# Rescheduling of the next image pair's projections and bf16 splits, and of the score tiles of rounds 6, 10 and 14

A Trainium2 kernel in raw Bass, reviewed for correctness before it was run.

## The reference

~~~python
import numpy as np
import jax
import jax.numpy as jnp
def _softmax(x, axis=-1):
    return jax.nn.softmax(x, axis=axis)
def _gelu(x):
    return jax.nn.gelu(x, approximate=True)
def _silu(x):
    return jax.nn.silu(x)
def _sigmoid(x):
    return jax.nn.sigmoid(x)
def _layernorm(x, axis=-1, eps=1e-05):
    m = jnp.mean(x, axis=axis, keepdims=True)
    v = jnp.var(x, axis=axis, keepdims=True)
    return (x - m) / jnp.sqrt(v + eps)
def _scatter_add(tgt, idx, src, axis=0):
    return tgt.at[idx].add(src)
def _segment_sum(src, seg, n):
    return jax.ops.segment_sum(src, seg, n)
kernel_name = 'mk_conv_seq_d4_conv_nhwc512_r4_7338f1'
def setup_inputs(seed: int=0):
    np.random.seed(seed)
    _w = jnp.asarray
    def _rec_inputs():
        import jax
        import jax.numpy as jnp
        _gk = jax.random.key(seed)
        x = -0.0002928 + 1 * jax.random.normal(jax.random.fold_in(_gk, 1), (8, 32, 32, 128), jnp.float32)
        return x
    x = _rec_inputs()
    def _L0_conv_setup():
        import jax, jax.numpy as jnp
        import numpy as np
        NUM_HEADS = 8
        NUM_GROUPS = 16
        EPS = 1e-05
        def _group_norm(x, scale, bias):
            B, H, W, C = x.shape
            g = NUM_GROUPS
            xg = x.reshape(B, H, W, g, C // g)
            mean = jnp.mean(xg, axis=(1, 2, 4), keepdims=True)
            var = jnp.var(xg, axis=(1, 2, 4), keepdims=True)
            xn = (xg - mean) * jax.lax.rsqrt(var + EPS)
            xn = xn.reshape(B, H, W, C)
            return xn * scale + bias
        key = jax.random.key(seed)
        k1, k2, k3 = jax.random.split(key, 3)
        B, H, W, C = (8, 32, 32, 128)
        x = jax.random.normal(k1, (B, H, W, C), dtype=jnp.float32)
        gn_scale = jnp.ones((C,), dtype=jnp.float32)
        gn_bias = jnp.zeros((C,), dtype=jnp.float32)
        w_qkv = jax.random.normal(k2, (C, 3 * C), dtype=jnp.float32) * C ** (-0.5)
        w_out = jax.random.normal(k3, (C, C), dtype=jnp.float32) * C ** (-0.5)
        b_out = jnp.zeros((C,), dtype=jnp.float32)
        return {'x': x, 'gn_scale': gn_scale, 'gn_bias': gn_bias, 'w_qkv': w_qkv, 'w_out': w_out, 'b_out': b_out}
    _L0_conv_all = _L0_conv_setup()
    _L0_conv_in = {k: v for k, v in _L0_conv_all.items() if k in ('gn_scale', 'gn_bias', 'w_qkv', 'w_out', 'b_out')}
    del _L0_conv_all
    def _L1_conv_setup():
        import jax, jax.numpy as jnp
        import numpy as np
        GROUPS = 32
        EPS = 1e-05
        NUM_HEADS = 8
        HEAD_DIM = 16
        CHANNELS = 128
        def group_norm(x, scale, bias):
            b, h, w, c = x.shape
            xg = x.reshape(b, h, w, GROUPS, c // GROUPS)
            mean = jnp.mean(xg, axis=(1, 2, 4), keepdims=True)
            var = jnp.var(xg, axis=(1, 2, 4), keepdims=True)
            xg = (xg - mean) * jax.lax.rsqrt(var + EPS)
            return xg.reshape(b, h, w, c) * scale + bias
        key = jax.random.key(seed)
        ks = jax.random.split(key, 8)
        b, hs, ws, c = (8, 32, 32, CHANNELS)
        inner = NUM_HEADS * HEAD_DIM
        return {'x': jax.random.normal(ks[0], (b, hs, ws, c), dtype=jnp.float32), 't': jax.random.normal(ks[1], (b,), dtype=jnp.float32), 'gn_scale': jnp.ones((c,), dtype=jnp.float32), 'gn_bias': jnp.zeros((c,), dtype=jnp.float32), 'w_qkv': jax.random.normal(ks[2], (c, 3 * inner), dtype=jnp.float32) * 0.02, 'b_qkv': jnp.zeros((3 * inner,), dtype=jnp.float32), 'w_out': jax.random.normal(ks[3], (inner, c), dtype=jnp.float32) * 0.02, 'b_out': jnp.zeros((c,), dtype=jnp.float32)}
    _L1_conv_all = _L1_conv_setup()
    _L1_conv_in = {k: v for k, v in _L1_conv_all.items() if k in ('t', 'gn_scale', 'gn_bias', 'w_qkv', 'b_qkv', 'w_out', 'b_out')}
    del _L1_conv_all
    def _L2_conv_setup():
        import jax, jax.numpy as jnp
        import numpy as np
        B, H, W, C = (4, 16, 16, 128)
        LN_EPS = 0.001
        key = jax.random.key(seed)
        ks = jax.random.split(key, 10)
        s = 1.0 / np.sqrt(C)
        return {'x': jax.random.normal(ks[0], (B, H, W, C), dtype=jnp.float32), 'ln_g': jnp.ones((C,), jnp.float32), 'ln_b': jnp.zeros((C,), jnp.float32), 'Wq': jax.random.normal(ks[1], (C, C), jnp.float32) * s, 'bq': jnp.zeros((C,), jnp.float32), 'Wk': jax.random.normal(ks[2], (C, C), jnp.float32) * s, 'bk': jnp.zeros((C,), jnp.float32), 'Wv': jax.random.normal(ks[3], (C, C), jnp.float32) * s, 'bv': jnp.zeros((C,), jnp.float32), 'Wp': jax.random.normal(ks[4], (C, C), jnp.float32) * s, 'bp': jnp.zeros((C,), jnp.float32)}
    _L2_conv_all = _L2_conv_setup()
    _L2_conv_in = {k: v for k, v in _L2_conv_all.items() if k in ('ln_g', 'ln_b', 'Wq', 'bq', 'Wk', 'bk', 'Wv', 'bv', 'Wp', 'bp')}
    del _L2_conv_all
    def _L3_conv_setup():
        import jax, jax.numpy as jnp
        import numpy as np
        GROUPS = 32
        EPS = 1e-05
        def _group_norm(x, gamma, beta):
            B, H, W, C = x.shape
            xg = x.reshape(B, H, W, GROUPS, C // GROUPS)
            mean = jnp.mean(xg, axis=(1, 2, 4), keepdims=True)
            var = jnp.var(xg, axis=(1, 2, 4), keepdims=True)
            xg = (xg - mean) * jax.lax.rsqrt(var + EPS)
            return xg.reshape(B, H, W, C) * gamma + beta
        key = jax.random.key(seed)
        ks = jax.random.split(key, 10)
        B, H, W, C = (2, 16, 16, 128)
        s = 1.0 / np.sqrt(C)
        return {'x': jax.random.normal(ks[0], (B, H, W, C), dtype=jnp.float32), 'gamma': jnp.ones((C,), jnp.float32), 'beta': jnp.zeros((C,), jnp.float32), 'wq': jax.random.normal(ks[1], (C, C), jnp.float32) * s, 'bq': jnp.zeros((C,), jnp.float32), 'wk': jax.random.normal(ks[2], (C, C), jnp.float32) * s, 'bk': jnp.zeros((C,), jnp.float32), 'wv': jax.random.normal(ks[3], (C, C), jnp.float32) * s, 'bv': jnp.zeros((C,), jnp.float32), 'wp': jax.random.normal(ks[4], (C, C), jnp.float32) * s, 'bp': jnp.zeros((C,), jnp.float32)}
    _L3_conv_all = _L3_conv_setup()
    _L3_conv_in = {k: v for k, v in _L3_conv_all.items() if k in ('gamma', 'beta', 'wq', 'bq', 'wk', 'bk', 'wv', 'bv', 'wp', 'bp')}
    del _L3_conv_all
    return {'x': x, 'L0_conv_gn_scale': _L0_conv_in['gn_scale'], 'L0_conv_gn_bias': _L0_conv_in['gn_bias'], 'L0_conv_w_qkv': _L0_conv_in['w_qkv'], 'L0_conv_w_out': _L0_conv_in['w_out'], 'L0_conv_b_out': _L0_conv_in['b_out'], 'L1_conv_t': _L1_conv_in['t'], 'L1_conv_gn_scale': _L1_conv_in['gn_scale'], 'L1_conv_gn_bias': _L1_conv_in['gn_bias'], 'L1_conv_w_qkv': _L1_conv_in['w_qkv'], 'L1_conv_b_qkv': _L1_conv_in['b_qkv'], 'L1_conv_w_out': _L1_conv_in['w_out'], 'L1_conv_b_out': _L1_conv_in['b_out'], 'L2_conv_ln_g': _L2_conv_in['ln_g'], 'L2_conv_ln_b': _L2_conv_in['ln_b'], 'L2_conv_Wq': _L2_conv_in['Wq'], 'L2_conv_bq': _L2_conv_in['bq'], 'L2_conv_Wk': _L2_conv_in['Wk'], 'L2_conv_bk': _L2_conv_in['bk'], 'L2_conv_Wv': _L2_conv_in['Wv'], 'L2_conv_bv': _L2_conv_in['bv'], 'L2_conv_Wp': _L2_conv_in['Wp'], 'L2_conv_bp': _L2_conv_in['bp'], 'L3_conv_gamma': _L3_conv_in['gamma'], 'L3_conv_beta': _L3_conv_in['beta'], 'L3_conv_wq': _L3_conv_in['wq'], 'L3_conv_bq': _L3_conv_in['bq'], 'L3_conv_wk': _L3_conv_in['wk'], 'L3_conv_bk': _L3_conv_in['bk'], 'L3_conv_wv': _L3_conv_in['wv'], 'L3_conv_bv': _L3_conv_in['bv'], 'L3_conv_wp': _L3_conv_in['wp'], 'L3_conv_bp': _L3_conv_in['bp']}
def reference(x, L0_conv_gn_scale, L0_conv_gn_bias, L0_conv_w_qkv, L0_conv_w_out, L0_conv_b_out, L1_conv_t, L1_conv_gn_scale, L1_conv_gn_bias, L1_conv_w_qkv, L1_conv_b_qkv, L1_conv_w_out, L1_conv_b_out, L2_conv_ln_g, L2_conv_ln_b, L2_conv_Wq, L2_conv_bq, L2_conv_Wk, L2_conv_bk, L2_conv_Wv, L2_conv_bv, L2_conv_Wp, L2_conv_bp, L3_conv_gamma, L3_conv_beta, L3_conv_wq, L3_conv_bq, L3_conv_wk, L3_conv_bk, L3_conv_wv, L3_conv_bv, L3_conv_wp, L3_conv_bp):
    import jax
    import jax.numpy as jnp
    def _L0_conv_ref(x, gn_scale, gn_bias, w_qkv, w_out, b_out):
        import jax, jax.numpy as jnp
        import numpy as np
        NUM_HEADS = 8
        NUM_GROUPS = 16
        EPS = 1e-05
        def _group_norm(x, scale, bias):
            B, H, W, C = x.shape
            g = NUM_GROUPS
            xg = x.reshape(B, H, W, g, C // g)
            mean = jnp.mean(xg, axis=(1, 2, 4), keepdims=True)
            var = jnp.var(xg, axis=(1, 2, 4), keepdims=True)
            xn = (xg - mean) * jax.lax.rsqrt(var + EPS)
            xn = xn.reshape(B, H, W, C)
            return xn * scale + bias
        B, H, W, C = x.shape
        n = NUM_HEADS
        hd = C // n
        skip = x
        xn = _group_norm(x, gn_scale, gn_bias)
        qkv = jnp.einsum('bhwc,cd->bhwd', xn, w_qkv)
        qkv = qkv.reshape(B, H * W, n, 3 * hd)
        qkv = qkv.transpose(0, 2, 3, 1).reshape(B * n, 3 * hd, H * W)
        q, k, v = jnp.split(qkv, 3, axis=1)
        scores = jnp.einsum('bcq,bck->bqk', q, k) * hd ** (-0.5)
        scores = jax.nn.softmax(scores, axis=-1)
        o = jnp.einsum('bqk,bck->bqc', scores, v)
        o = o.reshape(B, n, H * W, hd).transpose(0, 2, 1, 3).reshape(B, H, W, C)
        out = jnp.einsum('bhwc,cd->bhwd', o, w_out) + b_out
        return out + skip
    def _L1_conv_ref(x, t, gn_scale, gn_bias, w_qkv, b_qkv, w_out, b_out):
        import jax, jax.numpy as jnp
        import numpy as np
        GROUPS = 32
        EPS = 1e-05
        NUM_HEADS = 8
        HEAD_DIM = 16
        CHANNELS = 128
        def group_norm(x, scale, bias):
            b, h, w, c = x.shape
            xg = x.reshape(b, h, w, GROUPS, c // GROUPS)
            mean = jnp.mean(xg, axis=(1, 2, 4), keepdims=True)
            var = jnp.var(xg, axis=(1, 2, 4), keepdims=True)
            xg = (xg - mean) * jax.lax.rsqrt(var + EPS)
            return xg.reshape(b, h, w, c) * scale + bias
        b, hs, ws, c = x.shape
        xn = group_norm(x, gn_scale, gn_bias)
        x_flat = xn.reshape(b, hs * ws, c)
        qkv = x_flat @ w_qkv + b_qkv
        qkv = qkv.reshape(b, hs * ws, NUM_HEADS, 3 * HEAD_DIM)
        q, k, v = jnp.split(qkv, 3, axis=-1)
        q = q / jnp.sqrt(jnp.float32(HEAD_DIM))
        q = q.transpose(0, 2, 1, 3)
        k = k.transpose(0, 2, 1, 3)
        v = v.transpose(0, 2, 1, 3)
        attn = jax.nn.softmax(jnp.einsum('bhqd,bhkd->bhqk', q, k), axis=-1)
        out = jnp.einsum('bhqk,bhkd->bhqd', attn, v)
        out = out.transpose(0, 2, 1, 3).reshape(b, hs * ws, NUM_HEADS * HEAD_DIM)
        h = out @ w_out + b_out
        h = h.reshape(b, hs, ws, c)
        return xn + h
    def _L2_conv_ref(x, ln_g, ln_b, Wq, bq, Wk, bk, Wv, bv, Wp, bp):
        import jax, jax.numpy as jnp
        import numpy as np
        B, H, W, C = (4, 16, 16, 128)
        LN_EPS = 0.001
        b, h_, w_, c = x.shape
        n = h_ * w_
        mu = jnp.mean(x, axis=-1, keepdims=True)
        var = jnp.var(x, axis=-1, keepdims=True)
        hn = (x - mu) * jax.lax.rsqrt(var + LN_EPS) * ln_g + ln_b
        hf = hn.reshape(b, n, c)
        q = hf @ Wq + bq
        k = hf @ Wk + bk
        v = hf @ Wv + bv
        scale = 1.0 / jnp.sqrt(jnp.asarray(c, x.dtype))
        scores = jnp.einsum('bqc,bkc->bqk', q, k) * scale
        attn = jax.nn.softmax(scores, axis=-1)
        o = jnp.einsum('bqk,bkc->bqc', attn, v)
        o = o @ Wp + bp
        return x + o.reshape(b, h_, w_, c)
    def _L3_conv_ref(x, gamma, beta, wq, bq, wk, bk, wv, bv, wp, bp):
        import jax, jax.numpy as jnp
        import numpy as np
        GROUPS = 32
        EPS = 1e-05
        def _group_norm(x, gamma, beta):
            B, H, W, C = x.shape
            xg = x.reshape(B, H, W, GROUPS, C // GROUPS)
            mean = jnp.mean(xg, axis=(1, 2, 4), keepdims=True)
            var = jnp.var(xg, axis=(1, 2, 4), keepdims=True)
            xg = (xg - mean) * jax.lax.rsqrt(var + EPS)
            return xg.reshape(B, H, W, C) * gamma + beta
        B, H, W, C = x.shape
        h_ = _group_norm(x, gamma, beta)
        q = jnp.einsum('bhwc,cd->bhwd', h_, wq) + bq
        k = jnp.einsum('bhwc,cd->bhwd', h_, wk) + bk
        v = jnp.einsum('bhwc,cd->bhwd', h_, wv) + bv
        q = q.reshape(B, H * W, C)
        k = k.reshape(B, H * W, C)
        v = v.reshape(B, H * W, C)
        scale = C ** (-0.5)
        attn = jax.nn.softmax(jnp.einsum('bqc,bkc->bqk', q, k) * scale, axis=-1)
        out = jnp.einsum('bqk,bkc->bqc', attn, v).reshape(B, H, W, C)
        proj = jnp.einsum('bhwc,cd->bhwd', out, wp) + bp
        return x + proj
    def _gn(v, G=32, eps=1e-05):
        B_, H_, W_, C_ = v.shape
        g = v.reshape(B_, H_, W_, G, C_ // G)
        m = jnp.mean(g, axis=(1, 2, 4), keepdims=True)
        s = jnp.var(g, axis=(1, 2, 4), keepdims=True)
        return ((g - m) / jnp.sqrt(s + eps)).reshape(v.shape)
    def _ln_c(v, eps=1e-06):
        m = jnp.mean(v, axis=-1, keepdims=True)
        s = jnp.var(v, axis=-1, keepdims=True)
        return (v - m) / jnp.sqrt(s + eps)
    def _ln_t(v, eps=1e-05):
        m = jnp.mean(v, axis=-1, keepdims=True)
        s = jnp.var(v, axis=-1, keepdims=True)
        return (v - m) / jnp.sqrt(s + eps)
    def _to_tokens(v):
        B_, H_, W_, C_ = v.shape
        return v.reshape(B_, H_ * W_, C_)
    def _from_tokens(t, like):
        return t.reshape(like.shape)
    x = _L0_conv_ref(x, L0_conv_gn_scale, L0_conv_gn_bias, L0_conv_w_qkv, L0_conv_w_out, L0_conv_b_out)
    x = _L1_conv_ref(x, L1_conv_t, L1_conv_gn_scale, L1_conv_gn_bias, L1_conv_w_qkv, L1_conv_b_qkv, L1_conv_w_out, L1_conv_b_out)
    x = _L2_conv_ref(x, L2_conv_ln_g, L2_conv_ln_b, L2_conv_Wq, L2_conv_bq, L2_conv_Wk, L2_conv_bk, L2_conv_Wv, L2_conv_bv, L2_conv_Wp, L2_conv_bp)
    x = _L3_conv_ref(x, L3_conv_gamma, L3_conv_beta, L3_conv_wq, L3_conv_bq, L3_conv_wk, L3_conv_bk, L3_conv_wv, L3_conv_bv, L3_conv_wp, L3_conv_bp)
    return x
_drawn_inputs = setup_inputs
def setup_inputs(seed=0):
    import zlib
    import numpy as np
    out = dict(_drawn_inputs(seed))
    spreads = {'L0_conv_gn_scale': (1.0, 0.2),
     'L0_conv_gn_bias': (0.0, 0.1),
     'L0_conv_b_out': (0.0, 0.1),
     'L1_conv_gn_scale': (1.0, 0.2),
     'L1_conv_gn_bias': (0.0, 0.1),
     'L1_conv_b_qkv': (0.0, 0.1),
     'L1_conv_b_out': (0.0, 0.1),
     'L2_conv_ln_g': (1.0, 0.2),
     'L2_conv_ln_b': (0.0, 0.1),
     'L2_conv_bq': (0.0, 0.774),
     'L2_conv_bk': (0.0, 0.8),
     'L2_conv_bv': (0.0, 0.1),
     'L2_conv_bp': (0.0, 0.1),
     'L3_conv_gamma': (1.0, 0.2),
     'L3_conv_beta': (0.0, 0.1),
     'L3_conv_bq': (0.0, 0.794),
     'L3_conv_bk': (0.0, 0.8),
     'L3_conv_bv': (0.0, 0.1),
     'L3_conv_bp': (0.0, 0.1)}
    factors = {'L1_conv_w_qkv': 3.841}
    for name, (base, spread) in spreads.items():
        noise = np.random.default_rng([zlib.crc32(name.encode()), seed]).standard_normal(out[name].shape)
        drawn = base * np.exp(spread * noise) if base else spread * noise
        out[name] = jnp.asarray(drawn.astype(out[name].dtype))
    for name, factor in factors.items():
        out[name] = (out[name] * factor).astype(out[name].dtype)
    return out
~~~

## The kernel before

This version passed the check below.

Parts that the change does not touch are left out, as marked.

~~~python
from contextlib import ExitStack
import numpy as np
import concourse.bass as bass
from concourse import mybir
P = 128
IMAGES, TOKENS, CHANNELS = 8, 1024, 128
PAIR = 2
STAGES = 8
NEXT = STAGES
HEAD_STAGES = 4
HEADS, HD = 8, 16
GROUP = 4
KT = TOKENS // P
HALF = TOKENS // 2
QT = KT // 2
ROUNDS = 4 * HEAD_STAGES
SLOTS = KT * ROUNDS
FULL_TILES = KT * (STAGES - HEAD_STAGES)
TILES = GROUP * KT
AHEAD = 3
FIRST_ROUNDS = 2
PROB_RING = 3
WORK_BANKS = 3
HEAD_SCALE = float(HD) ** -0.5
FULL_SCALE = float(CHANNELS) ** -0.5
GN_EPS, LN_EPS = 1e-5, 1e-3
Q_PART = [0, 0, 0, 1, 1, 2]
K_PART = [0, 1, 2, 0, 1, 0]
STACK = HD * len(Q_PART)
SHIFT = 2
TWO_ONES = float(np.uint32(0x3F803F80).view(np.float32))
F32, BF16 = mybir.dt.float32, mybir.dt.bfloat16
ALU = mybir.AluOpType
ACT = mybir.ActivationFunctionType
AX_X = mybir.AxisListType.X
GN_STEPS, LN_STEPS = 8, 4
LN_STAGES = [4, 5]
NO_BANK = ("stats", "apply", "lnstats", "lnapply", "second_k0", "second_k1", "second_q0", "second_q1")
TAKEN_BY_ACT = ("in", "turn", "back", "q", "k", "v", "turned")
def layer_of(s):
    return s % STAGES // 2
def projections(s):
    return [(n, s) for n in ("k0", "k1", "q0", "q1", "v0", "v1")]
def seconds(s):
    return [("second_" + n, s) for n, _ in projections(s)[:4]]
def head_chunks(then):
    at = {}
    def put(slot, *names):
        at.setdefault(slot, []).extend(names)
    put(2, ("in0", 1))
    put(3, ("in1", 1))
    for s in range(HEAD_STAGES):
        a = 4 * KT * s
        if s >= 1:
            put(a - 4, ("out0", s - 1))
            put(a + 4, ("out1", s - 1))
        if s + 1 < HEAD_STAGES:
            for i, n in enumerate(("stats", "gn1", "gn2", "apply")):
                put(a + 5 + i, (n, s + 1))
            for i, n in enumerate(seconds(s + 1)):
                put(a + 10 + i, n)
        else:
            for i, n in zip((5, 6, 8, 10, 12, 13),
                            ("turn0", "turn1", "lnstats", "lnapply", "back0", "back1")):
                put(a + i, (n, s + 1))
            if then:
                for i, n in zip((21, 22, 24, 26, 28, 30), ("in0", "in1", "stats", "gn1", "gn2", "apply")):
                    put(a + i, (n, NEXT))
        for i, n in enumerate(projections(s + 1)):
            put(a + (9 if s + 1 < HEAD_STAGES else 14) + i, n)
    for r in range(FIRST_ROUNDS, ROUNDS):
        put(KT * (r - 1) + 5, ("shift", r))
    return at
def full_chunks(then):
    at = {}
    def put(s, t, *names):
        at.setdefault((s, t), []).extend(names)
    for s in range(HEAD_STAGES, STAGES):
        n = s + 1
        if s == HEAD_STAGES:
            put(s, -1, ("out0", s - 1))
            put(s, -0.5, ("out1", s - 1))
            put(s, 1, ("turn0", n), ("turn1", n))
            put(s, 1.5, ("lnstats", n))
            put(s, 2.5, ("lnapply", n))
            put(s, 3, ("back0", n))
            put(s, 3.5, ("back1", n))
        else:
            put(s, 0, ("out0", s - 1))
            put(s, 3, ("out1", s - 1))
            if n < STAGES:
                put(s, 3.5, ("stats", n))
                put(s, 4, ("gn1", n))
                put(s, 4.5, ("gn2", n))
                put(s, 4.5, ("apply", n))
        if n < STAGES:
            for c, t in zip(projections(n), (5.5, 5.5, 5.5, 5.5, 6.5, 7.5)):
                put(s, t, c)
    if then:
        for c, t in zip(projections(NEXT), (-1, -1, -0.5, -0.5, 0, 0.5)):
            put(HEAD_STAGES, t, c)
        for c, t in zip(seconds(NEXT), (0, 0, 0.5, 0.5)):
            put(HEAD_STAGES, t, c)
    put(STAGES - 1, 4.5, ("turned0", STAGES - 2))
    put(STAGES - 1, 5, ("turned1", STAGES - 2))
    return at
def tile_slots():
    at = {}
    for r in range(FIRST_ROUNDS, ROUNDS):
        for n in range(TILES):
            slot = KT * (r - 1) - AHEAD
            slot = slot + n // GROUP if r > FIRST_ROUNDS else (slot + KT) * n // TILES
            at.setdefault(slot, []).append((r, n))
    return at
class Plan:
    FIRST = [("in0", NEXT), ("in1", NEXT), ("stats", NEXT), ("gn1", NEXT), ("gn2", NEXT),
             ("apply", NEXT), *projections(NEXT), *seconds(NEXT)]
    def __init__(self, main, then):
        self.main, self.then = main, then
        self.heads, self.fulls, self.tiles = head_chunks(then), full_chunks(then), tile_slots()
        self.order = []
        if main:
            for slot in range(SLOTS):
                self.order += self.slot(slot)
            self.full_order = self.one_head()
            self.order += self.full_order
        else:
            self.order += [("chunk", c) for c in self.FIRST]
            for r in self.next_rounds():
                self.order += [("tile", (r, n)) for n in range(TILES)]
                self.order.append(("chunk", ("shift", r)))
        self.stages = (list(range(1, STAGES)) if main else [])
        if then:
            self.stages.insert(HEAD_STAGES, NEXT)
        self.gn_stages = [s for s in self.stages if s not in LN_STAGES]
        self.head_stages = [s for s in self.stages if s < HEAD_STAGES or s == NEXT]
        self.rounds = (list(range(FIRST_ROUNDS, ROUNDS)) if main else []) + self.next_rounds()
        self.bank, self.before, self.use, self.takes, held, n = {}, {}, {}, {}, {}, 0
        for item in self.order:
            kind, key = item
            if kind == "chunk" and key[0] in NO_BANK or kind not in ("chunk", "tile", "turn"):
                continue
            bank = n % WORK_BANKS
            n += 1
            self.bank[item], self.before[item] = bank, held.get(bank)
            held[bank] = item
            if kind == "chunk":
                self.use[key] = len(self.use)
                self.takes[key] = sum(self.taker(c) == self.taker(key) for c in self.takes)
    def taker(self, chunk):
        return "act" if chunk[0].rstrip("01") in TAKEN_BY_ACT else "dve"
    def next_rounds(self):
        return [ROUNDS + r for r in range(FIRST_ROUNDS)] if self.then else []
    def slot(self, slot):
        tiles = [("tile", t) for t in self.tiles.get(slot, [])]
        chunks = [("chunk", c) for c in self.heads.get(slot, [])]
        return [("pair", 2 * slot), *tiles[0:2], ("pair", 2 * slot + 1), *tiles[2:3],
                ("values", slot - 1), *tiles[3:], *chunks]
    def one_head(self):
        first = [[("chunk", c) for c in self.fulls.get((HEAD_STAGES, t), [])] for t in (-1, -0.5)]
        order = [("values", SLOTS - 1), ("outputs", ROUNDS - 1), ("scores", 0), ("scores", 1),
                 *first[0], ("back", ROUNDS - 1), ("norm", 0), *first[1]]
        tiles = []
        for r in self.next_rounds():
            tiles += [("tile", (r, n)) for n in range(TILES)]
            tiles.append(("chunk", ("shift", r)))
        if self.then:
            tiles.insert(TILES + 3, tiles.pop(TILES))
        tiles_from, tiles_to = 5, FULL_TILES - 2
        def take(n):
            taken = tiles[:n]
            del tiles[:n]
            return taken
        for n in range(FULL_TILES):
            s, t = HEAD_STAGES + n // KT, n % KT
            share = -(-len(tiles) // (tiles_to - n)) if tiles_from <= n < tiles_to else 0
            order += [("turn", (n, 0)), ("turn", (n, 1))]
            if n + 1 < FULL_TILES:
                order.append(("norm", n + 1))
            order += take(share // 4)
            if n + 2 < FULL_TILES:
                order.append(("scores", n + 2))
            order += [("chunk", c) for c in self.fulls.get((s, t), [])]
            if t >= QT:
                steps = [(s, 0, 2 * (t - QT) + k) for k in range(2)]
            elif s > HEAD_STAGES:
                steps = [(s - 1, 1, k) for k in range(3 * t, min(3 * t + 3, KT))]
            else:
                steps = []
            left = share - share // 4
            for i, step in enumerate(steps):
                order += [("value", step), *take(left // 3)]
            order += [("chunk", c) for c in self.fulls.get((s, t + 0.5), [])]
            if steps:
                order += take(left - len(steps) * (left // 3))
        s = STAGES - 1
        for k in range(KT):
            order.append(("value", (s, 1, k)))
            if k in (1, 4):
                order.append(("chunk", ("out0" if k == 1 else "turned0", s)))
        return order + [("chunk", ("out1", s)), ("chunk", ("turned1", s))]
    def tile_ordinal(self, r, n):
        return TILES * self.rounds.index(r) + n
def attention_blocks(nc, x, weights, vectors, averages, out):
    with ExitStack() as ctx:
        def sb(name, shape, dt=F32):
            return ctx.enter_context(nc.sbuf_tensor(name, shape, dt))
        def psum(name, shape, dt=F32):
            return ctx.enter_context(nc.psum_tensor(name, shape, dt))
        loop_sems = []
        def sem(name):
            s = ctx.enter_context(nc.semaphore(name))
            loop_sems.append(s)
            return s
        w = sb("w", [P, weights.shape[1]])
        vec = sb("vec", [P, vectors.shape[1]])
        qbias = sb("qbias", [P, 4])
        obias = sb("obias", [P, 4])
        avg = sb("avg", [P, 3 * P])
        minus_half = sb("minus_half", [P, KT])
        xin = sb("xin", [P, PAIR, KT, CHANNELS])
        x_next = sb("x_next", [P, TOKENS])
        xT = sb("xT", [P, PAIR, TOKENS])
        hT = sb("hT", [P, PAIR, TOKENS])
        xtok = sb("xtok", [P, KT, CHANNELS])
        q32 = sb("q32", [P, PAIR, TOKENS])
        k32 = sb("k32", [P, PAIR, TOKENS])
        q_parts = sb("q_parts", [P, 3, 2, HALF], BF16)
        k_parts = sb("k_parts", [P, 3, 2, HALF], BF16)
        rest = sb("rest", [P, 2, HALF])
        q_stack = sb("q_stack", [P, PAIR * HEADS * TOKENS], BF16)
        k_stack = sb("k_stack", [P, PAIR * HEADS * TOKENS], BF16)
        v_heads = sb("v_heads", [P, PAIR, KT, HEADS, 2 * HD])
        v_full = sb("v_full", [P, PAIR, KT, CHANNELS])
        probs = sb("probs", [P, PROB_RING, GROUP, HALF])
        o_turn = sb("o_turn", [P, 2, HALF // 32, 32])
        o_scale = sb("o_scale", [P, 2, HALF // 32, 32])
        o_inv = sb("o_inv", [P, 2, HALF // 32])
        oT = sb("oT", [P, 2, TOKENS])
        part_max = sb("part_max", [P, 2, TILES])
        neg_max = sb("neg_max", [P, 2, TILES // 2])
        shift_parts = sb("shift_parts", [TILES // 2, 2, P], BF16)
        stats = sb("stats", [P, KT, nc.vector.BN_STATS_DIM])
        mv = sb("mv", [P, KT, 2])
        gmean = sb("gmean", [P, 1])
        dev = sb("dev", [P, 1])
        var_in = sb("var_in", [P, 1])
        var_eps = sb("var_eps", [P, KT])
        rstd = sb("rstd", [P, KT])
        gscale = sb("gscale", [P, 1])
        gshift = sb("gshift", [P, 2])
        neg_max1 = sb("neg_max1", [P, 4])
        sum1 = sb("sum1", [P, 4])
        inv1 = sb("inv1", [P, 4])
        qs = q_stack[:, :].rearrange("p (i a h t) -> p i a h t", i=PAIR, a=2, h=HEADS)
        ks = k_stack[:, :].rearrange("p (i a h t) -> p i a h t", i=PAIR, a=2, h=HEADS)
        p_full = probs[:, 0, :, :].rearrange("p (n a) k -> p n (a k)", n=2)
        pT_full = [q_stack[:, HEADS * TOKENS:].bitcast(F32).rearrange("p (k q) -> p k q", k=QT),
                   probs[:, 1:3, :, :].rearrange("p n (m a) k -> p (n m) (a k)", m=2)]
        ident = avg[:, 2 * P:3 * P]
        group_avg = {0: avg[:, 0:P], 1: avg[:, P:2 * P], 3: avg[:, P:2 * P]}
        def w_of(layer, n):
            return w[:, (3 * layer + n) * P:(3 * layer + n + 1) * P]
        def w_out(layer, g=0):
            n = 12 + (2 * layer + g if layer < 2 else 2 + layer)
            return w[:, n * P:(n + 1) * P]
        def vec_of(layer, n):
            return vec[:, 5 * layer + n:5 * layer + n + 1]
        pairs = psum("pairs", [P, 2, 2, HALF])
        outs = psum("outs", [P, HALF])
        work = psum("work", [P, WORK_BANKS, HALF])
        scratch = {n: nc.dram_tensor(f"{n}_scratch", [3, 2 * HEADS, HD, HALF], BF16, kind="Internal").ap()
                   for n in "qk"}
        averages_loaded = sem("averages_loaded")
        vectors_loaded = sem("vectors_loaded")
        weights_loaded = sem("weights_loaded")
        value_bias = sem("value_bias")
        qbias_ready = sem("qbias_ready")
        image_loaded = [sem("image0_loaded"), sem("image1_loaded")]
        bank_full = sem("bank_full")
        taken_by = {n: sem(f"taken_by_{n}") for n in ("act", "dve")}
        gn_step = sem("gn_step")
        ln_step = sem("ln_step")
        rstd_ready = sem("rstd_ready")
        h_ready = sem("h_ready")
        rest_ready = sem("rest_ready")
        second_ready = sem("second_ready")
        third_ready = sem("third_ready")
        parts_out = {n: sem(f"{n}_parts_out") for n in "qk"}
        stacked = {n: sem(f"{n}_stacked") for n in "qk"}
        tile_full = sem("tile_full")
        tile_max = sem("tile_max")
        max_ready = sem("max_ready")
        shift_hi = sem("shift_hi")
        shift_in = sem("shift_in")
        pair_full = sem("pair_full")
        exp_done = sem("exp_done")
        pv_done = sem("pv_done")
        o_turned = sem("o_turned")
        o_inverse = sem("o_inverse")
        o_scaled = sem("o_scaled")
        o_ready = sem("o_ready")
        f_scores = sem("f_scores")
        f_max = sem("f_max")
        f_exp = sem("f_exp")
        f_inv = sem("f_inv")
        f_norm = sem("f_norm")
        f_turned = sem("f_turned")
        f_copied = [sem("f_copied_lo"), sem("f_copied_hi")]
        f_pv = sem("f_pv")
        f_out = sem("f_out")
        y_stored = sem("y_stored")
        def run(plan, loads, stores):
            use = plan.use
            main, then = plan.main, plan.then
            def half_of(name):
                return int(name[-1]) if name[-1] in "01" else 0
            def kind_of(name):
                return name if name in ("gn1", "gn2") else name.rstrip("01")
            def x_of(s):
                return x_next[:, :] if s == NEXT else xT[:, s % 2, :]
            def tiles_of(half):
                return slice(QT * half, QT * (half + 1))
            def result_of(s):
                return xtok[:, :, :] if s % 2 == 0 else hT[:, 1, :].rearrange("p (j c) -> p j c", j=KT)
            def h_of(s):
                return xtok[:, :, :].rearrange("p j c -> p (j c)") if s == NEXT else hT[:, s % 2, :]
            def whole_of(n, s):
                return {"q": q32, "k": k32}[n][:, 1 if s == NEXT else s % 2, :]
            def parts_of(name):
                return k_parts if name[0] == "k" else q_parts
# ... lines 332 to 335 left out
            with nc.Block() as block:
                @block.sync
                def _(sp):
# ... lines 339 to 354 left out
                    def shift(r):
                        first = GROUP * (r // 2 % 2)
                        sp.wait_ge(*taken("shift", r))
                        for j in range(SHIFT):
                            row = qs[STACK + j:STACK + j + 1, r // 4 % 2, r % 2, first:first + GROUP, :]
                            sp.dma_start(row.rearrange("o h (n q) -> o (h n) q", n=QT),
                                         shift_parts[:, j, :]).then_inc(shift_in, 16)
                    def store(i, image):
                        sp.wait_ge(*taken("turned1", STAGES - PAIR + i))
                        sp.dma_start(image, result_of(i)).then_inc(y_stored, 16)
                    if not main:
# ... lines 366 to 369 left out
                        load(1)
                        stack(NEXT)
                        for r in plan.rounds:
                            shift(r)
# ... lines 374 to 376 left out
                    if then:
                        sp.wait_ge(*taken("in1", 1))
                        load(0)
                        load(1)
                    for r in range(FIRST_ROUNDS, ROUNDS):
                        if r % 4 == 3 and r // 4 + 1 < HEAD_STAGES:
                            stack(r // 4 + 1)
                        shift(r)
                    if then:
                        stack(NEXT)
                    for kind, key in plan.full_order:
                        if kind == "chunk" and key[0] == "shift":
# ... lines 389 to 396 left out
                def _(pool):
# ... lines 398 to 405 left out
                    def split_rest(s, i):
                        name = projections(s)[i][0]
                        n = 4 * plan.head_stages.index(s) + i
                        pool.wait_ge(*taken(name, s))
# ... lines 410 to 415 left out
                    def split_third(s, i):
                        name = projections(s)[i][0]
                        n = 4 * plan.head_stages.index(s) + i
                        pool.wait_ge(second_ready, n + 1)
# ... lines 420 to 435 left out
                    if not main:
                        inverse_root(NEXT)
                        split(NEXT)
                        return
                    for s in range(HEAD_STAGES):
# ... lines 441 to 448 left out
                    if then:
                        inverse_root(NEXT)
                    scale_outputs(ROUNDS - 1)
                    if then:
                        split(NEXT)
                    for s in range(HEAD_STAGES + 1, STAGES):
                        inverse_root(s)
                @block.scalar
                def _(act):
                    def chunk(name, s):
                        kind, half, layer = kind_of(name), half_of(name), layer_of(s)
                        cols = slice(HALF * half, HALF * (half + 1))
                        if kind == "apply":
                            act.wait_ge(gn_step, GN_STEPS * (plan.gn_stages.index(s) + 1))
                            nc.scalar.activation(h_of(s), x_of(s), ACT.Identity, bias=gshift[:, 1:2],
# ... lines 464 to 502 left out
                        elif kind == "shift":
                            nc.scalar.copy(shift_parts[:, 0, :], bank[0:TILES // 2, 0:P]
                                           ).then_inc(shift_hi, 1)
                        elif kind == "turned":
# ... lines 507 to 524 left out
                    def full_copy(n):
                        act.wait_ge(f_turned, 2 * n + 1)
                        m, t = n // KT, n % KT
                        if m >= 1 and t % QT == 0:
                            act.wait_ge(f_pv, 2 * m - 1 + t // QT)
                        nc.scalar.copy(pT_full[0][:, :, P * t:P * (t + 1)],
                                       work[:, plan.bank["turn", (n, 0)], :].rearrange(
# ... lines 532 to 536 left out
                    if not main:
# ... lines 538 to 541 left out
                        return
                    for slot in range(SLOTS):
                        exp(slot, 0)
                        exp(slot, 1)
                        for c in plan.heads.get(slot, []):
                            chunk(*c)
                    for kind, key in plan.full_order:
# ... lines 549 to 557 left out
                def _(dve):
                    def chunk(name, s):
# ... lines 560 to 563 left out
                        if kind == "stats":
                            source = ("in1", s) if s in (1, NEXT) else ("out1", s - 2)
                            dve.wait_ge(*taken(*source))
                            for t in range(2):
# ... lines 568 to 582 left out
                        elif kind == "gn2":
                            dve.wait_ge(bank_full, use[name, s] + 1)
                            nc.vector.tensor_scalar(var_eps[:, 0:1], bank_of(name, s)[:, 0:1], GN_EPS,
                                                    None, ALU.add).then_inc(taken_by["dve"], 1)
                        elif kind == "apply":
                            dve.wait_ge(rstd_ready, plan.stages.index(s) + 1)
                            nc.vector.tensor_tensor(gscale[:, :], rstd[:, 0:1], vec_of(layer, 0),
# ... lines 590 to 616 left out
                        elif kind == "shift":
                            dve.wait_ge(shift_hi, plan.rounds.index(s) + 1)
                            nc.vector.tensor_tensor(shift_parts[:, 1, :],
                                                    bank_of(name, s)[0:TILES // 2, 0:P],
                                                    shift_parts[:, 0, :], ALU.subtract
                                                    ).then_inc(taken_by["dve"], 1)
# ... lines 623 to 630 left out
                    def tile_maximum(r, n):
                        t = plan.tile_ordinal(r, n)
                        dve.wait_ge(tile_full, t + 1)
                        nc.vector.tensor_reduce(part_max[:, r % 2, n:n + 1],
                                                work[:, plan.bank["tile", (r, n)], :], AX_X, ALU.max,
                                                negate=True).then_inc(tile_max, 1)
                        if n == TILES - 1:
                            dve.wait_ge(tile_max, t + 1)
                            nc.vector.tensor_reduce(neg_max[:, r % 2, :],
# ... lines 640 to 670 left out
                    def full_copy(n):
                        dve.wait_ge(f_turned, 2 * n + 2)
                        m, t = n // KT, n % KT
                        if m >= 1 and t % QT == 0:
                            dve.wait_ge(f_pv, 2 * m - 1 + t // QT)
                        nc.vector.tensor_copy(pT_full[1][:, :, P * t:P * (t + 1)],
                                              work[:, plan.bank["turn", (n, 1)], :].rearrange(
                                                  "p (k q) -> p k q", q=P)).then_inc(f_copied[1], 1)
                    if not main:
# ... lines 680 to 697 left out
                        return
                    for slot in range(SLOTS):
                        r = slot // KT - 1
                        if r >= 0 and slot % KT == 1:
                            turn_outputs(r)
                        if r >= 0 and slot % KT == (7 if r % 4 < 2 else 3):
                            turn_back(r)
                        for t in plan.tiles.get(slot, []):
                            tile_maximum(*t)
                        for c in plan.heads.get(slot, []):
                            chunk(*c)
                    for kind, key in plan.full_order:
# ... lines 710 to 724 left out
                def _(pe):
# ... lines 726 to 734 left out
                    def chunk(name, s):
# ... lines 736 to 741 left out
                        if kind == "in":
                            if s == NEXT:
                                pe.wait_ge(image_loaded[0], 16)
                            for j in range(QT):
                                last = nc.tensor.transpose(bank[:, P * j:P * (j + 1)],
                                                           xin[:, s % 2, QT * half + j, :], ident)
                        elif kind == "gn1":
                            pe.wait_ge(gn_step, GN_STEPS * plan.gn_stages.index(s) + 3)
# ... lines 750 to 762 left out
                        elif kind == "v":
                            for j in range(QT):
                                t = QT * half + j
                                last = nc.tensor.matmul(bank[:, P * j:P * (j + 1)],
                                                        h_of(s)[:, P * t:P * (t + 1)], w_of(layer, 2),
                                                        start=True, stop=True)
                        elif kind == "shift":
                            pe.wait_ge(max_ready, plan.rounds.index(s) + 1)
                            last = nc.tensor.transpose(bank[0:TILES // 2, 0:P], neg_max[:, s % 2, :],
                                                       ident)
                        elif kind == "out":
# ... lines 774 to 782 left out
                        elif kind in ("turn", "turned"):
                            pe.wait_ge(*taken(f"out{half}", s - 2 if kind == "turn" else s))
                            for j in range(QT):
                                t = QT * half + j
                                last = nc.tensor.transpose(bank[:, P * j:P * (j + 1)],
                                                           xT[:, s % 2, P * t:P * (t + 1)], ident)
                        elif kind == "back":
                            pe.wait_ge(ln_step, LN_STEPS * (LN_STAGES.index(s) + 1))
                            for j in range(QT):
                                last = nc.tensor.transpose(bank[:, P * j:P * (j + 1)],
                                                           xtok[:, QT * half + j, :], ident)
                        last.then_inc(bank_full, 1)
                    def score_tile(r, n):
                        i, head = r // 4 % 2, GROUP * (r // 2 % 2) + n // KT
                        t, keys = n // 2 % QT, n % 2
                        if n == 0 and r % 4 == 0:
                            stage = r // 4 if r < ROUNDS else NEXT
                            for name in "kq":
                                pe.wait_ge(stacked[name], 96 * (plan.head_stages.index(stage) + 1))
# ... lines 802 to 806 left out
                    def pair(u, n):
                        t, r, key = 2 * u + n, u // KT, u % KT
                        if key == 0 and n == 0 and r >= FIRST_ROUNDS:
                            pe.wait_ge(shift_in, 32 * (plan.rounds.index(r) + 1))
                        if t >= 2:
                            pe.wait_ge(exp_done, t - 1)
                        for h in range(2):
                            head = GROUP * (r // 2 % 2) + 2 * n + h
                            last = nc.tensor.matmul(
                                pairs[:, t % 2, h, :],
                                ks[0:STACK + SHIFT, r // 4 % 2, key // QT, head,
                                   P * (key % QT):P * (key % QT + 1)],
                                qs[0:STACK + SHIFT, r // 4 % 2, r % 2, head, :], start=True, stop=True)
                        last.then_inc(pair_full, 1)
                    def values(u):
                        r, key = u // KT, u % KT
                        pe.wait_ge(exp_done, 2 * (u + 1))
                        if key == 0 and r > 0:
                            pe.wait_ge(o_turned, r)
                        for h in range(GROUP):
                            last = nc.tensor.matmul(outs[2 * HD * h:2 * HD * (h + 1), :],
                                                    v_heads[:, r // 4 % 2, key,
                                                            GROUP * (r // 2 % 2) + h, :],
                                                    probs[:, u % PROB_RING, h, :],
                                                    start=key == 0, stop=key == KT - 1)
# ... lines 832 to 846 left out
                    def full_turn(n, half):
                        pe.wait_ge(f_norm, n + 1)
                        wait_for_bank(("turn", (n, half)))
                        for j in range(QT):
                            k = QT * half + j
                            last = nc.tensor.transpose(work[:, plan.bank["turn", (n, half)],
                                                            P * j:P * (j + 1)],
                                                       p_full[:, n % 2, P * k:P * (k + 1)], ident)
                        last.then_inc(f_turned, 1)
                    def full_value(s, half, k):
                        m = s - HEAD_STAGES
                        if k == 0:
                            copied = KT * m + (half + 1) * QT
                            pe.wait_ge(f_copied[0], copied)
                            pe.wait_ge(f_copied[1], copied)
# ... lines 862 to 866 left out
                        last = nc.tensor.matmul(outs[:, :], v_full[:, s % 2, k, :],
                                                pT_full[k // QT][:, k % QT, HALF * half:HALF * (half + 1)],
                                                start=k == 0, stop=k == KT - 1)
                        if k == KT - 1:
# ... lines 871 to 909 left out
def kernel(**inputs):
# ... lines 911 to 915 left out
    C = CHANNELS
# ... lines 917 to 946 left out
    args = [nc.dram_tensor(n, v.shape, _mybir.dt.from_np(v.dtype), kind="ExternalInput").ap()
            for n, v in arrays.items()]
    out = nc.dram_tensor("out", (IMAGES, TOKENS, C), _mybir.dt.float32, kind="ExternalOutput").ap()
# ... lines 950 to 953 left out
~~~

## The change

The change evens out the load around the switch from the eight-head stages to the one-head stages. The second bf16 parts of the next pair's q and k are started earlier and spread over more slots, and its v projections, which nothing needs soon, are put off behind them. Score tiles of the later rounds with `r % 4 == 2` move from four per slot to three per slot, then five per slot. The prologue list `FIRST` gets the same priority, with splits before v. Banks and semaphore counts still come from the one `order` list.

~~~diff
--- before.py
+++ after.py
@@ -96,26 +96,32 @@
         if n < STAGES:
             for c, t in zip(projections(n), (5.5, 5.5, 5.5, 5.5, 6.5, 7.5)):
                 put(s, t, c)
     if then:
-        for c, t in zip(projections(NEXT), (-1, -1, -0.5, -0.5, 0, 0.5)):
+        for c, t in zip(projections(NEXT), (-1, -1, -0.5, -0.5, 2, 2.5)):
             put(HEAD_STAGES, t, c)
-        for c, t in zip(seconds(NEXT), (0, 0, 0.5, 0.5)):
+        for c, t in zip(seconds(NEXT), (-0.5, 0, 1, 1.5)):
             put(HEAD_STAGES, t, c)
     put(STAGES - 1, 4.5, ("turned0", STAGES - 2))
     put(STAGES - 1, 5, ("turned1", STAGES - 2))
     return at
 def tile_slots():
     at = {}
     for r in range(FIRST_ROUNDS, ROUNDS):
+        slot = KT * (r - 1) - AHEAD
+        if r == FIRST_ROUNDS:
+            slots = [(slot + KT) * n // TILES for n in range(TILES)]
+        elif r % 4 == 2:
+            slots = [slot + t for t in range(KT) for _ in range(GROUP - 1 if t < QT else GROUP + 1)]
+        else:
+            slots = [slot + n // GROUP for n in range(TILES)]
         for n in range(TILES):
-            slot = KT * (r - 1) - AHEAD
-            slot = slot + n // GROUP if r > FIRST_ROUNDS else (slot + KT) * n // TILES
-            at.setdefault(slot, []).append((r, n))
+            at.setdefault(slots[n], []).append((r, n))
     return at
 class Plan:
     FIRST = [("in0", NEXT), ("in1", NEXT), ("stats", NEXT), ("gn1", NEXT), ("gn2", NEXT),
-             ("apply", NEXT), *projections(NEXT), *seconds(NEXT)]
+             ("apply", NEXT), *projections(NEXT)[:3], seconds(NEXT)[0], projections(NEXT)[3],
+             *seconds(NEXT)[1:], *projections(NEXT)[4:]]
     def __init__(self, main, then):
         self.main, self.then = main, then
         self.heads, self.fulls, self.tiles = head_chunks(then), full_chunks(then), tile_slots()
         self.order = []
~~~

## The check

The check is the build for the chip, then a run in the instruction-level simulator with its race detector on. The run must end, and the outputs must be finite and agree with the reference within bounds. The ways it can end:

A. it passes
B. a data race: two accesses to the same memory (SBUF, PSUM or DRAM) that nothing orders, a PSUM bank conflict among them
C. a semaphore race: a wait that different increments can meet, or an increment or clear that is not ordered with a wait and can change what the wait sees
D. deadlock or hang: instructions wait on each other for ever, whether the build finds the cycle, the simulator stops, or the run times out
E. NaN or inf turns up in an output or on the way
F. wrong values: finite, but they differ from the reference by more than the check allows
G. a read of memory that was never written or still holds another tile's data, or an access out of bounds
H. the build refuses the kernel: no space, an operand or instruction that the hardware rules do not allow, or a check of the builder such as low-precision accumulation
I. the chip stops the program with an error

## The review, before the run

**Counts and banks.** `bank`, `before`, `use` and `takes` are all computed from `self.order`. Moving items therefore renumbers the waits of every engine together. No chunk is added or dropped.

**Tile slots.** For r = 6, 10 and 14 the list has 4·3 + 4·5 = 32 entries, which equals `TILES`. The last tile stays at `slot + 7 = KT*(r-1)+4`, one slot before `("shift", r)` at `KT*(r-1)+5`. `slot()` takes `tiles[0:2]`, `tiles[2:3]` and `tiles[3:]`, so five tiles fit. PE and DVE walk the same list, so three work banks give no cycle. `part_max` and `neg_max` are still indexed by `r % 2`, and one engine writes them, with a wait on `tile_max` at the last tile of every round. This part looks safe.

**FIRST.** Slices `[:3]`, `[3]` and `[4:]` of the projections, with `[0]` and `[1:]` of the seconds, cover all ten entries once. Each second follows its own projection. Safe.

**Seconds.** `second_k0` moves to -0.5 and follows k0, k1, q0 and q1. Pool reaches `split(NEXT)` after `scale_outputs(ROUNDS - 1)`, whose DVE input comes from `("outputs", ROUNDS - 1)`, earlier in the order. `second_q1` at 1.5 follows `lnstats` of stage 5. Pool's `inverse_root(5)` comes after `split(NEXT)`, and `lnapply` at 2.5 waits for it. No second depends on `lnapply`, so there is no cycle.

**The v projections of NEXT deserve the least trust.** The v chunk reads `h_of(s)[:, P * t:P * (t + 1)]`. For `NEXT`, `h_of` returns `xtok`, not `hT`. So `xtok` must hold the next pair's normalised image until v1 has been read.

The same buffer serves the layer norm of stage 5. The `back` chunk transposes `xtok[:, QT * half + j, :]` after `ln_step`, so `lnapply` of stage 5 must write `xtok`. The `turn` copy very probably fills it too, although that line is left out.

In stage 4 the schedule puts `turn0` and `turn1` at t = 1, `lnstats` at 1.5 and `lnapply` at 2.5.

- Before the change, v0 and v1 stood at 0 and 0.5, ahead of the turns on PE. ACT takes a turn only after its `bank_full`, so every v read was complete before `xtok` was rewritten.
- After the change, v0 stands at 2 and v1 at 2.5. In the 2.5 list `lnapply` is put first and v1 second.

**What orders v against these writes.** The banked items run turn0 (b), turn1 (b+1), turn(2,0) (b+2), turn(2,1) (b), v0 (b+1), v1 (b+2). No score tiles intervene, because `tiles_from` is 5.

v0 therefore waits until turn1 has been taken, which places it after the turn copies. If those write `xtok`, v0 multiplies stage 5's raw tokens, not NEXT's normalised image.

v1 waits only for the copy of turn(2,0). Nothing makes PE wait for `ln_step` before `back0` at t = 3. Nothing shown makes `lnapply` wait for v0 or v1: it follows `rstd_ready`, which comes from Pool after `lnstats` and does not depend on v.

DVE's other visible waits at n = 2 concern turn(2,1), norm 3 and scores 4, all placed before v0. If `lnapply` runs on ACT, which takes v0 first, v1 remains unordered. Thus the `lnapply` write and the PE read of `xtok` in v1 have no order in either direction.

This happens in any run with `main` and `then` both set. The prologue is unaffected, since it has no stage-5 layer norm. Without a race detector, the next pair's v in stage 0 would be wrong, though finite.

**Other buffers.** `v_heads` for NEXT is written later than before, but stage 2's readers of that half are finished and its next readers are in the following trip. `rest`, `q_parts` and `k_parts` keep their Pool order. Shapes, dtypes and numerics do not change.

The detector should object during the run, before the outputs are compared. A miss would leave wrong values.

A 4%, B 74%, C 1%, D 3%, E 1%, F 15%, G 1%, H 1%, I 0%

Forecast: B

## The result

The version failed with a data race.

~~~text
RaceCondition: Single-core race (core 0)
WRITE(xtok) without proper synchronization with prior op READ(xtok) which is PE instruction #1729, but this WRITE is only synchronized with PE instructions through #1728.
Prior Instruction I-6220 :  PE Matmult wait:S[taken_by_act]>=38 out=[dt.float32@work_set:[[1536, 128], [1, 128]]] in=[dt.float32@w_set+256:[[2304, 128], [1, 128]], dt.float32@xtok_set:[[1024, 128], [1, 128]]] start_tensor_calc=True stop_tensor_calc=True tile_size=(128, 128) tile_position=(0, 0) 
Current Instruction I-3151 : DVE TensorScalarPtr wait:S[rstd_ready]>=6 out=[dt.float32@xtok_set:[[1024, 128], [1, 128]]] in=[dt.float32@xtok_set:[[1024, 128], [1, 128]], dt.float32@mv_set:[[16, 128], [1, 1]], dt.float32@rstd_set:[[8, 128], [1, 1]]] op0=AluOpType.subtract reverse0=False op1=AluOpType.mult reverse1=False apply_transpose=False is_tensor_scalar_addr=False is_scalar_tensor_tensor=False is_tensor_tensor_scan=False negate_second_output=False 
~~~

## The repair

A later version passed the same check. Against the failing version:

~~~diff
--- before.py
+++ after.py
@@ -91,19 +91,19 @@
             if n < STAGES:
                 put(s, 3.5, ("stats", n))
                 put(s, 4, ("gn1", n))
                 put(s, 4.5, ("gn2", n))
                 put(s, 4.5, ("apply", n))
         if n < STAGES:
             for c, t in zip(projections(n), (5.5, 5.5, 5.5, 5.5, 6.5, 7.5)):
                 put(s, t, c)
     if then:
-        for c, t in zip(projections(NEXT), (-1, -1, -0.5, -0.5, 2, 2.5)):
+        for c, t in zip(projections(NEXT), (-1, -1, -0.5, -0.5, 0, 0.5)):
             put(HEAD_STAGES, t, c)
         for c, t in zip(seconds(NEXT), (-0.5, 0, 1, 1.5)):
             put(HEAD_STAGES, t, c)
     put(STAGES - 1, 4.5, ("turned0", STAGES - 2))
     put(STAGES - 1, 5, ("turned1", STAGES - 2))
     return at
 def tile_slots():
     at = {}
     for r in range(FIRST_ROUNDS, ROUNDS):
~~~

## Why

**The fault.** The changed line `for c, t in zip(projections(NEXT), (-1, -1, -0.5, -0.5, 2, 2.5)):` moves `v0` and `v1` of `NEXT` from t = 0 and 0.5 to t = 2 and 2.5. For that stage `h_of` returns `xtok`. In the same stage 4, `xtok` is needed for stage 5's layer norm: `turn0` and `turn1` at t = 1, `lnstats` at 1.5, `lnapply` at 2.5.

**Reading the message.**
- The read takes weights at `w_set+256`. That is `w_of(0, 2)`, since (3·0+2)·128 = 256: the v weights of layer 0. Of the layer-0 stages, only `NEXT` takes its input from `xtok`. The columns start at 0, so this is `v0` with t = 0.
- The write is a DVE instruction that works on `xtok` in place with `mv` and `rstd`, so it is `lnapply`. `plan.stages` is [1, 2, 3, 4, 8, 5, 6, 7], so `rstd_ready>=6` is stage 5, if `lnapply` uses the index formula shown under `apply`.

**Why `v0` starts late.** Count the chunks that ACT takes, in order.
- The head slots give 2 (`in` of stage 1), 24 (projections of stages 1 to 4), 4 (`turn` and `back` of stage 4) and 2 (`in` of `NEXT`), which makes 32.
- `k0`, `k1`, `q0` and `q1` of `NEXT` make 36. `turn0` and `turn1` of stage 5 make 38.

The wait `taken_by_act>=38` on `v0` is therefore the release of its bank by `turn1`. The bank order agrees: turn0, turn1, turn(2,0), turn(2,1), v0, over three banks.

**Why `lnapply` does not wait.** `rstd_ready` comes from Pool, after statistics over the turned tokens. That chain never passes through `v0`. DVE is covered only through PE #1728, and #1729 is the first matmul of `v0`. In PE's list `("scores", 4)` stands directly before `v0`, which fits #1728, but its handler is left out.

**A second harm behind the race.** `lnapply` reads `xtok` in place, so stage 5's raw tokens must already be there. The `turn` copies are the evident source, although that line is left out. `v0` is ordered after those copies, so the detector has nothing to say about them, yet `v0` would then multiply stage 5's tokens. A wait of `lnapply` on `v0` and `v1` would silence the message and leave that wrong (not run).

**The repair.** Its one changed line returns `v0` and `v1` to 0 and 0.5. PE then issues both before `turn0` and `turn1`. ACT takes a turn only after that turn's `bank_full`, and the statistics and `lnapply` follow. All v reads of `NEXT` thus precede stage 5's rewrites of `xtok`. This is a cure: the order and the data are both right, and the run passed the comparison.

**Not involved.** The new times of `seconds(NEXT)`, the 3/5 split in `tile_slots` and the reordered `FIRST` all remain in the passing version.

**Not settled.** No run shows the output values of the failing version. The conflict of `v1` with the later tiles of `lnapply` was never reached by a message.

## On a chip

It would very probably do harm: the overview page of the Trainium skill calls unsynchronised access by independent engines to one memory a real hazard. The code order also places `v0` after the turn copies, so v would be formed from the wrong tokens whatever the timing, provided those copies fill `xtok`. No chip run is shown.

## The review in hindsight

The forecast was right. The deciding step was "For `NEXT`, `h_of` returns `xtok`, not `hT`", followed by placing `turn0`, `turn1`, `lnstats` and `lnapply` against the new v times. The bank count that put `v0` behind turn1 is confirmed by `taken_by_act>=38`.

One detail was narrower than the result. The review wrote "Nothing shown makes `lnapply` wait for v0 or v1", but then allowed that `lnapply` might run on ACT and closed on "the PE read of `xtok` in v1". The write is on DVE and the read named by the tool is the first matmul of `v0`. The engine of `lnapply` stands in lines left out, so this could not be read off.

The review also saw the wrong data behind the race. The in-place operand in the message now supports its guess that the turn copies fill `xtok`.

## What to carry to other kernels

When a schedule moves a reader later, look up the physical buffer it reads, through every alias such as `h_of`, and list what else writes that buffer between the old and the new position. Counts and banks that are recomputed from one list do not protect a data buffer that was ordered only by its place in the list. If an ordered writer has already replaced the data, a further wait of a later writer on the reader may remove the race report but not the wrong value; move the reader back before the first write that replaces its data, and check that this write waits for the reader.
